# A change to a kernel

A Trainium2 kernel in raw Bass. Each change is traced through the code before it is run; then its result is given, and at the end why.

## The kernel

This version passes the check below. Parts that the changes do not touch are left out, as marked.

~~~python
from contextlib import ExitStack
import numpy as np
import concourse.bass as bass
from concourse import mybir
F32 = mybir.dt.float32
BF16 = mybir.dt.bfloat16
I32 = mybir.dt.int32
ALU = mybir.AluOpType
ACT = mybir.ActivationFunctionType
AX = mybir.AxisListType
P = 128
S = 256
HEADS = 16
# ... lines 14 to 16 left out
WIN = 17
ROWS = S // 16 + 2
# ... lines 19 to 62 left out
    at, cols, parts = {}, 0, []
# ... lines 64 to 67 left out
        at[name] = (cols, a.shape[1])
# ... lines 69 to 74 left out
        self.sem, self.per = nc.alloc_semaphore(name=name), per
    def at(self, t, k):
        return t * self.per + k
class Chain:
    def __init__(self, eng, steps, t):
        self.eng, self.steps, self.t, self.n = eng, steps, t, 0
    def did(self, ins):
        self.n += 1
        ins.then_inc(self.steps.sem, 1)
    def settle(self):
        self.eng.wait_ge(self.steps.sem, self.steps.at(self.t, self.n))
    def end(self):
        assert self.n == self.steps.per, (self.n, self.steps.per)
def network(nc, ins, out):
    NB = ins["L0_attn_x"].shape[0]
# ... lines 90 to 92 left out
    with ctx:
        def sb(name, shape, dt=F32):
            return ctx.enter_context(nc.sbuf_tensor(name, shape, dt))
        bank = [ctx.enter_context(nc.psum_tensor(f"bank{i}", [P, 512], F32)) for i in range(8)]
# ... lines 97 to 106 left out
        mix = sb("mix", [P, HEADS, 8])
# ... lines 108 to 130 left out
        with nc.cleanup_on_exit():
            stored = Signal(nc, "stored")
            with nc.Block() as block:
                @block.sync
                def _(sp):
                    xv = x_all[:, :].rearrange("p (t d) -> p t d", d=P)
                    half = NB
# ... lines 138 to 140 left out
def setup(nc, ins, g):
    wt, const, bias_row, ones_row, col, c = (g[k] for k in ("wt", "const", "bias_row", "ones_row", "col", "c"))
    bank, wqx, er_win, mix, wd2, x_all = (g[k] for k in ("bank", "wqx", "er_win", "mix", "wd2", "x_all"))
    with ExitStack() as ctx:
        def sb(name, shape, dt=F32):
            return ctx.enter_context(nc.sbuf_tensor(name, shape, dt))
# ... lines 147 to 156 left out
        loaded, x_in, prepared, turned, moved, chain = (Signal(nc, n) for n in (
# ... lines 158 to 197 left out
        with nc.Block() as block:
            @block.sync
            def _(sp):
# ... lines 201 to 203 left out
                for par in range(2):
                    for i in range(8):
                        rows = slice(64 * par + 8 * i, 64 * par + 8 * i + 8)
# ... lines 207 to 213 left out
            def _(dve):
# ... lines 215 to 242 left out
                for b in range(7):
                    lo, hi = 4 * b, min(4 * b + 4, NWT)
                    dve.wait_ge(turned.sem, b + 1)
# ... lines 246 to 263 left out
                dve.tensor_copy(er_rev[:, :], bank[6][:, :]).then_inc(er_ready.sem, 1)
            @block.tensor
            def _(pe):
                pe.wait_ge(prepared.sem, 1)
                for b in range(7):
                    lo, hi = 4 * b, min(4 * b + 4, NWT)
                    for k in range(lo, hi):
                        rows = 8 if k == GW1 else P
                        last = pe.transpose(bank[b][:, (k - lo) * P:(k - lo) * P + rows], raw[0:rows, k, :],
                                            c("ident")[0:rows, 0:rows])
                    last.then_inc(turned.sem, 1)
                pe.matmul(bank[7][:, 0:HEADS], c("spread_heads")[0:HEADS, :], thT[:, :], start=True, stop=True).then_inc(small_ps.sem, 1)
# ... lines 276 to 289 left out
def norm_stats(dve, g, ln, t):
    n, x = ln["n"], x_tiles(g, t, ln["n"])
    ch = Chain(dve, ln["steps"], t)
# ... lines 293 to 301 left out
    ch.did(dve.scalar_tensor_tensor(out=ln["var"][:, :], in0=ln["apart"][:, :], scalar=P / 4, in1=ln["mv"][:, :, 1], op0=ALU.mult, op1=ALU.add))
# ... lines 303 to 305 left out
def norm_apply(dve, g, ln, t):
    n, x = ln["n"], x_tiles(g, t, ln["n"])
    dve.wait_ge(ln["rstd_ready"].sem, ln["rstd_ready"].at(t, 1))
    for k in range(n):
        dve.tensor_scalar(ln["xn"][:, k, :], x[:, k, :], ln["mean"][:, k:k + 1], ln["rstd"][:, k:k + 1],
                          ALU.subtract, ALU.mult).then_inc(ln["xn_ready"].sem, 1)
def norm_vector(dve, g, ln, t):
    norm_stats(dve, g, ln, t)
    norm_apply(dve, g, ln, t)
def norm_pool(pool, ln, t):
    pool.wait_ge(ln["var_ready"].sem, ln["var_ready"].at(t, 1))
    pool.tensor_tensor(ln["rstd"][:, :], ln["var"][:, :], ln["power"][:, :], ALU.pow).then_inc(ln["rstd_ready"].sem, 1)
def norm_pool_setup(pool, ln):
    pool.memset(ln["power"][:, :], -0.5).then_inc(ln["power_set"].sem, 1)
    pool.wait_ge(ln["power_set"].sem, 1)
def turn_tokens(pe, g, ln, ps, signal, t):
    for k in range(ln["n"]):
        pe.wait_ge(ln["xn_ready"].sem, ln["xn_ready"].at(t, k + 1))
        last = pe.transpose(ps[:, k * P:(k + 1) * P], ln["xn"][:, k, :], g["c"]("ident"))
    last.then_inc(signal.sem, 1)
def add_bias(pe, g, out, row, stop):
    return pe.matmul(out, g["ones_row"][:, :], g["bias_row"][:, row * P:(row + 1) * P], start=False, stop=stop)
def each_turn(eng, n, turn):
    if n > 1:
        with eng.Fori(0, n - 1) as t:
            turn(t, t + 1)
    turn(n - 1, None)
def ffn0(nc, g, NB, pre):
    N = 4
    with ExitStack() as ctx:
        sb = lambda name, shape, dt=F32: ctx.enter_context(nc.sbuf_tensor(name, shape, dt))
        ln = norm_parts(nc, sb, pre, N)
        xT = sb(pre + "xT", [P, N * P])
        y = sb(pre + "y", [P, N, P])
        xT_ps, xT_ready, y_ps, chain = Signal(nc, pre + "xT_ps"), Signal(nc, pre + "xT_ready"), Signal(nc, pre + "y_ps"), Signal(nc, pre + "chain", 2)
        turned, prod = g["bank"][0], g["bank"][1]
        turns = NB * 2 // N
        with nc.Block() as block:
            @block.vector
            def _(dve):
                def turn(t, nxt):
                    ch = Chain(dve, chain, t)
                    if nxt is not None:
                        norm_stats(dve, g, ln, nxt)
                    dve.wait_ge(y_ps.sem, y_ps.at(t, 1))
                    ch.did(dve.tensor_scalar(y[:, :, :], prod[:, :].rearrange("p (k d) -> p k d", d=P), 100.0, -100.0, ALU.min, ALU.max))
                    if nxt is not None:
                        norm_apply(dve, g, ln, nxt)
                    ch.settle()
                    x = x_tiles(g, t, N)
                    ch.did(dve.scalar_tensor_tensor(out=x, in0=y[:, :, :], scalar=0.5, in1=x, op0=ALU.mult, op1=ALU.add))
                    ch.settle()
                    ch.end()
# ... lines 359 to 366 left out
            def _(act):
                with act.Fori(0, turns) as t:
                    act.wait_ge(xT_ps.sem, xT_ps.at(t, 1))
                    act.copy(xT[:, :], turned[:, :]).then_inc(xT_ready.sem, 1)
            @block.tensor
            def _(pe):
                def turn(t, nxt):
                    pe.wait_ge(xT_ready.sem, xT_ready.at(t, 1))
                    for k in range(N):
                        pe.matmul(prod[:, k * P:(k + 1) * P], xT[:, k * P:(k + 1) * P], g["wt"][:, WF0, :], start=True, stop=False)
                        last = add_bias(pe, g, prod[:, k * P:(k + 1) * P], B_F0, True)
                    last.then_inc(y_ps.sem, 1)
                    if nxt is not None:
                        turn_tokens(pe, g, ln, turned, xT_ps, nxt)
                turn_tokens(pe, g, ln, turned, xT_ps, 0)
                each_turn(pe, turns, turn)
def ffn1(nc, g, NB, pre):
    N, E = 4, 8
    with ExitStack() as ctx:
        sb = lambda name, shape, dt=F32: ctx.enter_context(nc.sbuf_tensor(name, shape, dt))
        ln = norm_parts(nc, sb, pre, N)
        xT = sb(pre + "xT", [P, N * P])
# ... lines 389 to 392 left out
        xT_ps, xT_ready, gate_ps = Signal(nc, pre + "xT_ps"), Signal(nc, pre + "xT_ready"), Signal(nc, pre + "gate_ps")
        y_ps = Signal(nc, pre + "y_ps", N)
        y_free = Signal(nc, pre + "y_free", N)
        chain = Signal(nc, pre + "chain", E * N)
        routing = Signal(nc, pre + "routing", 6)
        turned, gate = g["bank"][0], g["bank"][1]
# ... lines 399 to 401 left out
        with nc.Block() as block:
# ... lines 403 to 439 left out
            def _(act):
                with act.Fori(0, turns) as t:
                    act.wait_ge(xT_ps.sem, xT_ps.at(t, 1))
                    act.copy(xT[:, :], turned[:, :]).then_inc(xT_ready.sem, 1)
            @block.tensor
            def _(pe):
                def gates(t):
                    pe.wait_ge(xT_ready.sem, xT_ready.at(t, 1))
# ... lines 448 to 450 left out
                def turn(t, nxt):
                    for k in range(N):
                        pe.wait_ge(y_free.sem, y_free.at(t, k + 1))
                        for half in range(2):
                            last = pe.matmul(y_banks[k % 2][half][:, :], xT[:, k * P:(k + 1) * P],
                                             g["wt"][:, WE1 + 4 * half:WE1 + 4 * half + 4, :].rearrange("p e d -> p (e d)"), start=True, stop=True)
                        last.then_inc(y_ps.sem, 1)
                    if nxt is not None:
                        turn_tokens(pe, g, ln, turned, xT_ps, nxt)
                        gates(nxt)
# ... lines 461 to 476 left out
def ffn2(nc, g, NB, pre):
    N, E = 4, 16
    NP = E // 2 + 1
    with ExitStack() as ctx:
        sb = lambda name, shape, dt=F32: ctx.enter_context(nc.sbuf_tensor(name, shape, dt))
        ln = norm_parts(nc, sb, pre, N)
        xT_new = sb(pre + "xT_new", [P, N * P])
        xT = sb(pre + "xT", [P, N * P])
        prob = sb(pre + "prob", [P, N, E])
# ... lines 486 to 503 left out
        chain = Signal(nc, pre + "chain", 2 * NP - 1)
# ... lines 505 to 512 left out
        with nc.Block() as block:
            @block.vector
            def _(dve):
# ... lines 516 to 531 left out
                def second(ch):
# ... lines 533 to 538 left out
                    dve.tensor_tensor(weight[:, :, :], prob[:, :, :], one2[:, :, :], ALU.mult).then_inc(s["weight_ready"].sem, 1)
# ... lines 540 to 595 left out
                dve.memset(parts[:, :, :, :], 0.0).then_inc(s["cleared"].sem, 1)
# ... lines 597 to 603 left out
                dve.wait_ge(s["cleared"].sem, 1)
# ... lines 605 to 613 left out
            def _(act):
                def x_in(t):
                    act.wait_ge(s["xT_ps"].sem, s["xT_ps"].at(t, 1))
                    act.copy(xT_new[:, :], misc[:, :]).then_inc(s["xT_ready"].sem, 1)
# ... lines 618 to 620 left out
                def adopt(t):
                    act.wait_ge(s["xT_ready"].sem, s["xT_ready"].at(t, 1))
                    act.copy(xT[:, :], xT_new[:, :]).then_inc(s["adopted"].sem, 1)
                def turn(t, nxt):
                    for j in range(NP):
                        act.wait_ge(pair_ps.sem, pair_ps.at(t, j + 1))
                        if j >= 2:
                            act.wait_ge(hid_ready.sem, hid_ready.at(t, j - 1))
                        act.activation(th[:, j % 2, :], gb[j % 2][:, :], ACT.Tanh, scale=0.5).then_inc(tanhed.sem, 1)
                        if nxt is not None:
                            if j == 2:
                                x_in(nxt)
                            if j == 4:
                                exponentials(nxt)
                    if nxt is not None:
                        adopt(nxt)
# ... lines 637 to 641 left out
            def _(pe):
                def logits(t):
                    pe.wait_ge(s["xT_ready"].sem, s["xT_ready"].at(t, 1))
# ... lines 645 to 660 left out
                def turn(t, nxt):
                    pe.wait_ge(s["adopted"].sem, s["adopted"].at(t, 1))
                    pe.wait_ge(s["wT_ready"].sem, s["wT_ready"].at(t, 1))
                    for j in range(NP):
# ... lines 665 to 673 left out
                        pe.matmul(ub[j % 2][:, :], wu, xT[:, :], start=True, stop=True).then_inc(pair_ps.sem, 1)
# ... lines 675 to 689 left out
def ffn3(nc, g, NB, pre):
    N, NH = 4, 3
    with ExitStack() as ctx:
        sb = lambda name, shape, dt=F32: ctx.enter_context(nc.sbuf_tensor(name, shape, dt))
        ln = norm_parts(nc, sb, pre, N)
        xT = sb(pre + "xT", [P, N * P])
        th = sb(pre + "th", [P, NH, N * P])
        hid = sb(pre + "hid", [P, NH, N * P])
        xT_ps, xT_ready = Signal(nc, pre + "xT_ps"), Signal(nc, pre + "xT_ready")
        part_ps, tanhed, hid_ready, down_ps = (Signal(nc, pre + n, NH) for n in ("part_ps", "tanhed", "hid_ready", "down_ps"))
        chain = Signal(nc, pre + "chain", NH)
# ... lines 701 to 704 left out
        with nc.Block() as block:
# ... lines 706 to 731 left out
            def _(act):
                def x_in(t):
                    act.wait_ge(xT_ps.sem, xT_ps.at(t, 1))
                    act.copy(xT[:, :], misc[:, :]).then_inc(xT_ready.sem, 1)
                def turn(t, nxt):
                    for j in range(NH):
                        act.wait_ge(part_ps.sem, part_ps.at(t, j + 1))
                        act.activation(th[:, j, :], gb[j][:, :], ACT.Tanh, scale=0.5).then_inc(tanhed.sem, 1)
                    if nxt is not None:
                        x_in(nxt)
# ... lines 742 to 744 left out
            def _(pe):
                def turn(t, nxt):
                    pe.wait_ge(xT_ready.sem, xT_ready.at(t, 1))
                    for j in range(NH):
                        pe.matmul(gb[j][:, :], g["wt"][:, WG3 + j, :], xT[:, :], start=True, stop=True)
                        pe.matmul(ub[j][:, :], g["wt"][:, WU3 + j, :], xT[:, :], start=True, stop=True).then_inc(part_ps.sem, 1)
                    if nxt is not None:
                        turn_tokens(pe, g, ln, misc, xT_ps, nxt)
                    pe.wait_ge(added.sem, added.at(t, 1))
                    for j in range(NH):
                        pe.wait_ge(hid_ready.sem, hid_ready.at(t, j + 1))
                        for k in range(N):
                            last = pe.matmul(acc[:, k * P:(k + 1) * P], hid[:, j, k * P:(k + 1) * P], g["wt"][:, WD3 + j, :],
                                             start=(j == 0 and k == 0), stop=(j == NH - 1), skip_group_check=True)
                        last.then_inc(down_ps.sem, 1)
                turn_tokens(pe, g, ln, misc, xT_ps, 0)
                each_turn(pe, turns, turn)
def att2(nc, g, NB, pre):
    N = 2
    with ExitStack() as ctx:
        sb = lambda name, shape, dt=F32: ctx.enter_context(nc.sbuf_tensor(name, shape, dt))
        ln = norm_parts(nc, sb, pre, N)
        xT = sb(pre + "xT", [P, S])
# ... lines 768 to 770 left out
        prob = sb(pre + "prob", [P, N, S])
# ... lines 772 to 776 left out
        chain = Signal(nc, pre + "chain", 3)
        turned, qk_b, v_b, score_b, probT_b, out_b = g["bank"][0:6]
        with nc.Block() as block:
            @block.vector
            def _(dve):
                def values_in(t):
                    dve.wait_ge(s["v_ps"].sem, s["v_ps"].at(t, 1))
                    dve.tensor_copy(v[:, :, :], v_b[:, 0:N * P].rearrange("p (k d) -> p k d", d=P)).then_inc(s["v_ready"].sem, 1)
                def turn(t, nxt):
# ... lines 786 to 789 left out
                    dve.tensor_reduce(low[:, :], score_b[:, :].rearrange("p (k j) -> p k j", j=S), AX.X, ALU.max, negate=True).then_inc(s["low_ready"].sem, 1)
# ... lines 791 to 795 left out
                    dve.wait_ge(s["out_ps"].sem, s["out_ps"].at(t, 1))
# ... lines 797 to 812 left out
            def _(act):
                def x_in(t):
                    act.wait_ge(s["xT_ps"].sem, s["xT_ps"].at(t, 1))
                    act.copy(xT[:, :], turned[:, 0:S]).then_inc(s["xT_ready"].sem, 1)
                def queries_and_keys(t):
                    act.wait_ge(s["qk_ps"].sem, s["qk_ps"].at(t, 1))
                    act.copy(qk[:, :, :], qk_b[:, :].rearrange("p (a i) -> p a i", a=2)).then_inc(s["qk_ready"].sem, 1)
                def turn(t, nxt):
                    act.wait_ge(s["low_ready"].sem, s["low_ready"].at(t, 1))
                    for k in range(N):
                        act.activation(prob[:, k, :], score_b[:, k * S:(k + 1) * S], ACT.Exp, bias=low[:, k:k + 1],
                                       accum_out=total[:, k:k + 1]).then_inc(s["exped"].sem, 1)
                    if nxt is not None:
                        x_in(nxt)
                    act.wait_ge(s["probT_ps"].sem, s["probT_ps"].at(t, 1))
                    act.copy(probT[:, :, :], probT_b[:, :].rearrange("p (k i) -> p k i", k=N)).then_inc(s["probT_ready"].sem, 1)
                    if nxt is not None:
                        queries_and_keys(nxt)
# ... lines 831 to 834 left out
            def _(pe):
                def project(t):
                    pe.wait_ge(s["xT_ready"].sem, s["xT_ready"].at(t, 1))
# ... lines 838 to 842 left out
                    last.then_inc(s["v_ps"].sem, 1)
                def turn(t, nxt):
# ... lines 845 to 862 left out
                    last.then_inc(s["out_ps"].sem, 1)
# ... lines 864 to 866 left out
def att0(nc, g, NB, pre):
    N, U, R = 2, S // 8, S // 16
    with ExitStack() as ctx:
        sb = lambda name, shape, dt=F32: ctx.enter_context(nc.sbuf_tensor(name, shape, dt))
        ln = norm_parts(nc, sb, pre, N)
        xT = sb(pre + "xT", [P, S])
# ... lines 873 to 880 left out
        prob = sb(pre + "prob", [P, 2, 2, S])
        probT = sb(pre + "probT", [P, N, HEADS, S])
        oT = sb(pre + "oT", [P, S])
# ... lines 884 to 889 left out
        bank = g["bank"]
        turned, qk_b, score_b, flip_b, o_b = bank[0], bank[1], bank[2:4], bank[4:6], bank[6]
        v_b, out_b = turned[:, S:2 * S], o_b[:, S:2 * S]
        qx_b = (bank[7], score_b[0])
        c = g["c"]
        def flipped(r, j):
            src = flip_b[r % 2][:, :].rearrange("p (k j h i) -> p k j h i", k=2, j=N, i=8)[:, :, j, :, :]
            dst = probT[:, j, :, 16 * r:16 * r + 16].rearrange("p h (k i) -> p k h i", k=2)
            return dst, src
        with nc.Block() as block:
            @block.vector
            def _(dve):
                def steps_in(t):
                    for w in range(4):
                        dve.wait_ge(qx_ps.sem, qx_ps.at(t, w + 1))
                        for m in range(2):
                            hp = 2 * w + m
                            for par in range(2):
                                rows = slice(64 * par, 64 * par + 64)
# ... lines 909 to 913 left out
                def values_in(t):
                    dve.wait_ge(s["proj_ps"].sem, s["proj_ps"].at(t, 1))
                    for n in range(N):
                        last = dve.tensor_copy(v[:, n, :].rearrange("p (h c) -> p h c", h=HEADS)[:, :, 0:DK],
                                               v_b[:, n * P:(n + 1) * P].rearrange("p (h d) -> p h d", d=DK))
                    last.then_inc(s["v_ready"].sem, 1)
                def turn(t, nxt):
# ... lines 921 to 948 left out
                    dve.wait_ge(s["out_ps"].sem, s["out_ps"].at(t, 1))
                    x = x_tiles(g, t, N)
                    dve.tensor_tensor(x, out_b.rearrange("p (k d) -> p k d", d=P), x, ALU.add).then_inc(s["added"].sem, 1)
                dve.memset(q_steps[:, :, :, :], 0.0).then_inc(s["cleared"].sem, 1)
                dve.memset(v[:, :, :], 0.0).then_inc(s["cleared"].sem, 1)
                dve.wait_ge(s["cleared"].sem, 2)
# ... lines 955 to 970 left out
                def turn(t, nxt):
                    if nxt is not None:
                        norm_pool(pool, ln, nxt)
                        heads_in(nxt, t)
# ... lines 975 to 979 left out
            def _(act):
                def x_in(t):
                    act.wait_ge(s["xT_ps"].sem, s["xT_ps"].at(t, 1))
                    act.copy(xT[:, :], turned[:, 0:S]).then_inc(s["xT_ready"].sem, 1)
                def queries_in(t):
                    act.wait_ge(s["proj_ps"].sem, s["proj_ps"].at(t, 1))
                    act.activation(q[:, :], qk_b[:, 0:S], ACT.Identity, bias=g["col"][:, 8:9]).then_inc(s["q_ready"].sem, 1)
                def keys_in(t):
                    act.activation(k[:, :], qk_b[:, S:2 * S], ACT.Identity, bias=g["col"][:, 9:10]).then_inc(s["k_ready"].sem, 1)
                def turn(t, nxt):
                    for r in range(R + 2):
# ... lines 991 to 997 left out
                        if r >= 2:
                            act.wait_ge(probT_ps.sem, probT_ps.at(t, r - 1))
                            act.copy(*flipped(r - 2, 0)).then_inc(moved_act.sem, 1)
# ... lines 1001 to 1008 left out
                    act.copy(oT[:, :], o_b[:, 0:S]).then_inc(s["oT_ready"].sem, 1)
# ... lines 1010 to 1014 left out
            def _(pe):
                def project(t):
                    pe.wait_ge(s["xT_ready"].sem, s["xT_ready"].at(t, 1))
# ... lines 1018 to 1029 left out
                def scores(t, r):
                    if r >= 2:
                        pe.wait_ge(exped.sem, exped.at(t, 2 * (r - 1)))
                    if r == 0:
                        pe.wait_ge(s["k_ready"].sem, s["k_ready"].at(t, 1))
# ... lines 1035 to 1052 left out
                def turn(t, nxt):
# ... lines 1054 to 1077 left out
                    pe.wait_ge(s["oT_ready"].sem, s["oT_ready"].at(t, 1))
# ... lines 1079 to 1081 left out
                    last.then_inc(s["out_ps"].sem, 1)
                pe.wait_ge(s["cleared"].sem, 2)
# ... lines 1084 to 1089 left out
def att3(nc, g, NB, pre):
    N = 2
    with ExitStack() as ctx:
        sb = lambda name, shape, dt=F32: ctx.enter_context(nc.sbuf_tensor(name, shape, dt))
        ln = norm_parts(nc, sb, pre, N)
        xT = sb(pre + "xT", [P, S])
# ... lines 1096 to 1108 left out
        oT = sb(pre + "oT", [P, S])
# ... lines 1110 to 1117 left out
        bank = g["bank"]
        turned, qk_b, swap_b, o_b, num_b, den_b = bank[0], bank[1], bank[2], bank[3], bank[4:6], bank[6:8]
        v_b = turned[:, S:2 * S]
        c = g["c"]
        flat = lambda a: a[:, :, :].rearrange("p a i -> p (a i)")
        with nc.Block() as block:
            @block.vector
            def _(dve):
# ... lines 1126 to 1138 left out
                def values_in(t):
                    dve.wait_ge(s["v_ps"].sem, s["v_ps"].at(t, 1))
                    for n in range(N):
                        last = dve.tensor_scalar(v[:, n, :].rearrange("p (h c) -> p h c", h=HEADS)[:, :, 0:DK],
                                                 v_b[:, n * P:(n + 1) * P].rearrange("p (h d) -> p h d", d=DK), -1.0, None, ALU.mult)
                    last.then_inc(s["v_ready"].sem, 1)
                def turn(t, nxt):
                    for h in range(HEADS):
# ... lines 1147 to 1157 left out
                        if nxt is not None:
                            if h == 0:
                                norm_vector(dve, g, ln, nxt)
# ... lines 1161 to 1168 left out
                    if nxt is not None:
                        dve.wait_ge(w_used.sem, w_used.at(t, HEADS))
                        values_in(nxt)
                    dve.wait_ge(s["out_ps"].sem, s["out_ps"].at(t, 1))
                    x = x_tiles(g, t, N)
                    dve.tensor_tensor(x, swap_b[:, 0:N * P].rearrange("p (k d) -> p k d", d=P), x, ALU.add).then_inc(added.sem, 1)
                dve.memset(v[:, :, :], 0.0).then_inc(s["cleared"].sem, 1)
                dve.wait_ge(s["cleared"].sem, 1)
                norm_vector(dve, g, ln, 0)
# ... lines 1178 to 1180 left out
                values_in(0)
                each_turn(dve, NB, turn)
            @block.gpsimd
            def _(pool):
                def picks(t, before):
                    pool.wait_ge(s["rot_ready"].sem, s["rot_ready"].at(t, 1))
                    for b in range(4):
                        hs = slice(4 * b, 4 * b + 4)
                        pick = c("head_of")[:, hs].unsqueeze(2).broadcast_to([P, 4, S])
                        if before is not None:
                            pool.wait_ge(num_ps.sem, num_ps.at(before, 4 * b + 4))
                        for kind, src in ((0, feat), (1, rot)):
                            pool.tensor_tensor(k_pick[:, kind, hs, :], src[:, 1:2, :].broadcast_to([P, 4, S]), pick, ALU.mult).then_inc(pick_ready.sem, 1)
                def turn(t, nxt):
                    if nxt is not None:
                        norm_pool(pool, ln, nxt)
                        picks(nxt, t)
                norm_pool_setup(pool, ln)
                norm_pool(pool, ln, 0)
                picks(0, None)
                each_turn(pool, NB, turn)
            @block.scalar
            def _(act):
                def x_in(t):
                    act.wait_ge(s["xT_ps"].sem, s["xT_ps"].at(t, 1))
                    act.copy(xT[:, :], turned[:, 0:S]).then_inc(s["xT_ready"].sem, 1)
                def linear(t):
                    act.wait_ge(s["qk_ps"].sem, s["qk_ps"].at(t, 1))
                    for a in range(2):
                        act.activation(lin[:, a, :], qk_b[:, a * S:(a + 1) * S], ACT.Identity, bias=g["col"][:, 10 + a:11 + a]).then_inc(lin_ready.sem, 1)
# ... lines 1211 to 1213 left out
                def queries(t):
                    act.wait_ge(s["feat_ready"].sem, s["feat_ready"].at(t, 1))
                    act.copy(q[:, 0, :], feat[:, 0, :]).then_inc(q_ready.sem, 1)
                    act.wait_ge(s["rot_ready"].sem, s["rot_ready"].at(t, 1))
                    act.copy(q[:, 1, :], rot[:, 0, :]).then_inc(q_ready.sem, 1)
                def turn(t, nxt):
                    for h in range(HEADS):
# ... lines 1221 to 1228 left out
                        if nxt is not None:
                            if h == 3:
                                x_in(nxt)
# ... lines 1232 to 1235 left out
                    if nxt is not None:
                        act.wait_ge(num_ps.sem, num_ps.at(t, HEADS))
                        queries(nxt)
                    act.wait_ge(w_used.sem, w_used.at(t, HEADS))
                    act.copy(oT[:, :], o_b[:, 0:S]).then_inc(s["oT_ready"].sem, 1)
                act.add_instruction(mybir.InstLoadActFuncSet(name=nc.get_next_instruction_name(), act_func_set_id=6))
                x_in(0)
                linear(0)
                exponentials(0)
                queries(0)
                each_turn(act, NB, turn)
            @block.tensor
            def _(pe):
                def project(t):
                    pe.wait_ge(s["xT_ready"].sem, s["xT_ready"].at(t, 1))
                    for a in range(2):
                        last = pe.matmul(qk_b[:, a * S:(a + 1) * S], g["wqkv3"][:, a * P:(a + 1) * P], xT[:, :], start=True, stop=True)
                    last.then_inc(s["qk_ps"].sem, 1)
                    for n in range(N):
                        pe.matmul(v_b[:, n * P:(n + 1) * P], xT[:, n * P:(n + 1) * P], g["wqkv3"][:, 2 * P:3 * P], start=True, stop=False)
                        last = add_bias(pe, g, v_b[:, n * P:(n + 1) * P], B_V3, True)
                    last.then_inc(s["v_ps"].sem, 1)
# ... lines 1258 to 1276 left out
                def turn(t, nxt):
# ... lines 1278 to 1280 left out
                    for h in range(HEADS):
                        if h + 1 < HEADS:
                            weights(t, h + 1)
                        values(t, h)
                        if nxt is not None:
                            if h == 2:
                                turn_tokens(pe, g, ln, turned, s["xT_ps"], nxt)
                            if h == 3:
                                project(nxt)
                            if h == 7:
                                swap(nxt)
                    if nxt is not None:
                        pe.wait_ge(s["rot_ready"].sem, s["rot_ready"].at(nxt, 1))
                    pe.wait_ge(s["oT_ready"].sem, s["oT_ready"].at(t, 1))
                    for n in range(N):
                        pe.matmul(swap_b[:, n * P:(n + 1) * P], oT[:, n * P:(n + 1) * P], g["wout3"][:, :], start=True, stop=False)
                        last = add_bias(pe, g, swap_b[:, n * P:(n + 1) * P], B_O3, True)
                    last.then_inc(s["out_ps"].sem, 1)
                pe.wait_ge(s["cleared"].sem, 1)
                turn_tokens(pe, g, ln, turned, s["xT_ps"], 0)
                project(0)
                swap(0)
                each_turn(pe, NB, turn)
def att1(nc, g, NB, pre):
    N, B, H, D = 2, 4, 16, 64
    U, KEYS, BK = 8, 3 * WIN, 6 * WIN
    G = H // 2
    with ExitStack() as ctx:
        sb = lambda name, shape, dt=F32: ctx.enter_context(nc.sbuf_tensor(name, shape, dt))
        ln = norm_parts(nc, sb, pre, N)
        xT = sb(pre + "xT", [P, ROWS, WIN])
        q = sb(pre + "q", [P, G, B * U, 4, 8])
        k = sb(pre + "k", [P, G, ROWS * WIN])
        v = sb(pre + "v", [BK, 2, H * D])
        masked = sb(pre + "masked", [P, 2, U, KEYS])
        moved = sb(pre + "moved", [P, U, KEYS])
        ex = sb(pre + "ex", [P, U, KEYS])
        low = sb(pre + "low", [P, U])
        total = sb(pre + "total", [P, U])
        prob = sb(pre + "prob", [P, 4 * (2 * BK + WIN)])
        mixed = sb(pre + "mixed", [BK, H, U, 8])
        oT = sb(pre + "oT", [P, G, S + 4])
        s = {n: Signal(nc, pre + n) for n in ("xT_ps", "xT_ready", "first_ps", "first_ready", "out_ps", "cleared", "out_read")}
        q_ps, q_act, q_dve = (Signal(nc, pre + n, G // 2) for n in ("q_ps", "q_act", "q_dve"))
        k_ps, k_ready = Signal(nc, pre + "k_ps", G), Signal(nc, pre + "k_ready", G)
        v_ps, v_act, v_dve, score_ps, masked_ready, low_ready, moved_ready, exped, prob_ready, pv_ps, oT_ready = (
            Signal(nc, pre + n, B) for n in ("v_ps", "v_act", "v_dve", "score_ps", "masked_ready", "low_ready", "moved_ready",
                                             "exped", "prob_ready", "pv_ps", "oT_ready"))
# ... lines 1329 to 1357 stand in the diff
                            dve.wait_ge(pv_ps.sem, pv_ps.at(t, b - 1))
                        dve.tensor_copy(v[:, b % 2, 0:512], v_b[0][0:BK, :]).then_inc(v_dve.sem, 1)
                        dve.wait_ge(score_ps.sem, score_ps.at(t, b + 1))
                        dve.tensor_tensor(masked[:, b % 2, :, :], score_b[:, 0:U * KEYS].rearrange("p (u k) -> p u k", k=KEYS),
# ... lines 1362 to 1367 stand in the diff
                        ch.did(dve.reciprocal(total[:, :], total[:, :]))
                        ch.settle()
                        if b >= 1:
                            dve.wait_ge(mix_ps.sem, mix_ps.at(t, 2 * b))
                        place = prob[:, :].rearrange("p (r c) -> p r c", r=4)[:, :, 0:2 * BK].rearrange("p r (u k) -> p r u k", u=2)[:, :, :, 0:KEYS]
# ... lines 1373 to 1437 stand in the diff
                        last = pe.matmul(v_b[half][0:BK, :], xT[:, 4 * b:4 * b + 6, :].rearrange("p r k -> p (r k)"),
                                         wv[:, 512 * half:512 * half + 512], start=True, stop=True)
                    last.then_inc(v_ps.sem, 1)
                    if b >= 1:
                        pe.wait_ge(masked_ready.sem, masked_ready.at(t, b))
                    for u in range(U):
                        row = 4 * b + u // 2
                        for gp in range(G):
                            four = gp // 2
                            last = pe.matmul(score_b[32 * four:32 * four + 32, u * KEYS:(u + 1) * KEYS],
# ... lines 1448 to 1496 stand in the diff
                        dst = out_ps[:, n * P:(n + 1) * P]
                        for gp in range(G):
# ... lines 1499 to 1504 stand in the diff
        'L2_ffn_Wu', 'L2_ffn_Wd', 'L2_ffn_Sg', 'L2_ffn_Su', 'L2_ffn_Sd', 'L3_attn_w_qkv', 'L3_attn_b_qkv',
        'L3_attn_w_out', 'L3_attn_b_out', 'L3_ffn_w_gate', 'L3_ffn_w_up', 'L3_ffn_w_down']
def kernel(**inputs):
    import numpy as _np
    import concourse.bacc as _bacc
    from concourse import mybir as _mybir
    from concourse.bass_utils import run_bass_kernel_spmd as _run
    nc = _bacc.Bacc("TRN2", target_bir_lowering=False, num_devices=1)
    arrays, aps = {}, {}
    for name in _INS + ["const"]:
        a = CONST if name == "const" else _np.ascontiguousarray(inputs[name])
        arrays[f"in_{name}_dram"] = a
        aps[name] = nc.dram_tensor(f"in_{name}_dram", a.shape, _mybir.dt.from_np(a.dtype), kind="ExternalInput").ap()
    shape = tuple(inputs["L0_attn_x"].shape)
    out = nc.dram_tensor("out_0_dram", shape, F32, kind="ExternalOutput").ap()
    network(nc, aps, out)
    r = _run(nc, [arrays], core_ids=[0])
    return r.results[0]["out_0_dram"]
~~~

## The check

Each version is built for the chip and then run in the instruction-level simulator with its race detector on. The run must end, and the outputs must be finite and agree with the reference within bounds. A version can fail by a data race, a semaphore race, a deadlock, NaN or inf, wrong values, a read of memory that it has not written, or a refusal by the build. The simulator fills memory that was never written with NaN and refuses most reads of bytes that still belong to an earlier tile.

## Change 1, to the kernel above

~~~diff
--- before.py
+++ after.py
@@ -1329,29 +1329,25 @@
         mix_ps, mixed_ready = Signal(nc, pre + "mix_ps", 2 * B), Signal(nc, pre + "mixed_ready", 2 * B)
         chain = Signal(nc, pre + "chain", 2 * B + 1)
         bank = g["bank"]
-        turned, qk_b, v_b, score_b, mix_b = bank[0], bank[1:3], bank[3:5], bank[5], bank[6:8]
+        turned, pv_b, v_b, score_b, mix_b = bank[0], bank[1:3], bank[3:5], bank[5], bank[6:8]
         out_ps = turned[:, S:2 * S]
         c = g["c"]
         window = c("window").rearrange("p (f u k) -> p f u k", f=2, u=U)
         def query_block(gp, half):
             rows = slice(D * half, D * half + D)
-            src = qk_b[(gp // 2) % 2][rows, (gp % 2) * S:(gp % 2 + 1) * S].rearrange("p (u i) -> p u i", i=8)
+            src = v_b[(gp // 2) % 2][rows, (gp % 2) * S:(gp % 2 + 1) * S].rearrange("p (u i) -> p u i", i=8)
             return q[rows, gp, :, 2 * (gp % 2) + half, :], src
         with nc.Block() as block:
             @block.vector
             def _(dve):
-                dve.memset(q[:, :, :, :, :].rearrange("p a b c d -> p (a b c d)"), 0.0).then_inc(s["cleared"].sem, 1)
-                dve.memset(prob[:, :], 0.0).then_inc(s["cleared"].sem, 1)
-                dve.memset(xT[:, :, :], 0.0).then_inc(s["cleared"].sem, 1)
-                dve.wait_ge(s["cleared"].sem, 3)
-                with dve.Fori(0, NB) as t:
-                    ch = Chain(dve, chain, t)
-                    norm_vector(dve, g, ln, t)
+                def queries_in(t):
                     for w in range(G // 2):
                         dve.wait_ge(q_ps.sem, q_ps.at(t, w + 1))
                         dve.wait_ge(q_act.sem, q_act.at(t, w + 1))
                         dve.tensor_copy(*query_block(2 * w + 1, 0))
                         dve.tensor_copy(*query_block(2 * w + 1, 1)).then_inc(q_dve.sem, 1)
+                def turn(t, nxt):
+                    ch = Chain(dve, chain, t)
                     for b in range(B):
                         dve.wait_ge(v_ps.sem, v_ps.at(t, b + 1))
                         if b >= 2:
@@ -1362,6 +1358,10 @@
                                           window[:, min(b, 1), :, :], ALU.add).then_inc(masked_ready.sem, 1)
                         dve.wait_ge(masked_ready.sem, masked_ready.at(t, b + 1))
                         dve.tensor_reduce(low[:, :], masked[:, b % 2, :, :], AX.X, ALU.max, negate=True).then_inc(low_ready.sem, 1)
+                        if nxt is not None and b == 0:
+                            norm_stats(dve, g, ln, nxt)
+                        if nxt is not None and b == 1:
+                            norm_apply(dve, g, ln, nxt)
                         dve.wait_ge(exped.sem, exped.at(t, b + 1))
                         ch.did(dve.tensor_reduce(total[:, :], ex[:, :, :], AX.X, ALU.add))
                         ch.settle()
@@ -1373,65 +1373,117 @@
                         dve.tensor_tensor(place, ex[:, :, :].rearrange("p (r u) k -> p r u k", u=2),
                                           total[:, :].rearrange("p (r u) -> p r u", u=2).unsqueeze(3).broadcast_to([P, 4, 2, KEYS]),
                                           ALU.mult).then_inc(prob_ready.sem, 1)
+                    if nxt is not None:
+                        queries_in(nxt)
                     dve.wait_ge(s["out_ps"].sem, s["out_ps"].at(t, 1))
                     x = x_tiles(g, t, N)
                     ch.did(dve.tensor_tensor(x, out_ps.rearrange("p (k d) -> p k d", d=P), x, ALU.add))
                     ch.settle()
                     ch.end()
+                dve.memset(q[:, :, :, :, :].rearrange("p a b c d -> p (a b c d)"), 0.0).then_inc(s["cleared"].sem, 1)
+                dve.memset(prob[:, :], 0.0).then_inc(s["cleared"].sem, 1)
+                dve.memset(xT[:, :, :], 0.0).then_inc(s["cleared"].sem, 1)
+                dve.wait_ge(s["cleared"].sem, 3)
+                norm_vector(dve, g, ln, 0)
+                queries_in(0)
+                each_turn(dve, NB, turn)
             @block.gpsimd
             def _(pool):
-                norm_pool_setup(pool, ln)
-                with pool.Fori(0, NB) as t:
-                    norm_pool(pool, ln, t)
+                def turn(t, nxt):
                     for b in range(B):
                         pool.wait_ge(low_ready.sem, low_ready.at(t, b + 1))
                         if b >= 1:
                             pool.wait_ge(exped.sem, exped.at(t, b))
                         pool.tensor_tensor(moved[:, :, :], masked[:, b % 2, :, :], low[:, :].unsqueeze(2).broadcast_to([P, U, KEYS]),
                                            ALU.add).then_inc(moved_ready.sem, 1)
+                        if nxt is not None and b == 0:
+                            norm_pool(pool, ln, nxt)
+                norm_pool_setup(pool, ln)
+                norm_pool(pool, ln, 0)
+                each_turn(pool, NB, turn)
             @block.scalar
             def _(act):
-                act.wait_ge(s["cleared"].sem, 3)
-                with act.Fori(0, NB) as t:
+                def x_in(t):
                     act.wait_ge(s["xT_ps"].sem, s["xT_ps"].at(t, 1))
                     act.copy(xT[:, 2:ROWS - 1, 1:WIN], turned[:, 1:1 + 16 * 15].rearrange("p (r k) -> p r k", k=16))
                     act.copy(xT[:, ROWS - 1, 1:WIN - 1], turned[:, 241:S])
                     act.copy(xT[:, :, 0], turned[:, 0:1].broadcast_to([P, ROWS])).then_inc(s["xT_ready"].sem, 1)
-                    for w in range(G // 2):
+                def queries_in(t, ws):
+                    for w in ws:
                         act.wait_ge(q_ps.sem, q_ps.at(t, w + 1))
                         act.copy(*query_block(2 * w, 0))
                         act.copy(*query_block(2 * w, 1)).then_inc(q_act.sem, 1)
+                def keys_in(t):
                     for gp in range(G):
                         act.wait_ge(k_ps.sem, k_ps.at(t, gp + 1))
-                        act.copy(k[:, gp, :], qk_b[gp % 2][:, 0:ROWS * WIN]).then_inc(k_ready.sem, 1)
+                        act.copy(k[:, gp, :], v_b[gp % 2][:, 0:ROWS * WIN]).then_inc(k_ready.sem, 1)
+                def first_in(t):
                     act.wait_ge(s["first_ps"].sem, s["first_ps"].at(t, 1))
                     act.copy(oT[:, :, 0], turned[:, 0:G]).then_inc(s["first_ready"].sem, 1)
-                    def values_in(b):
-                        act.wait_ge(v_ps.sem, v_ps.at(t, b + 1))
-                        if b >= 2:
-                            act.wait_ge(pv_ps.sem, pv_ps.at(t, b - 1))
-                        act.copy(v[:, b % 2, 512:1024], v_b[1][0:BK, :]).then_inc(v_act.sem, 1)
-                    values_in(0)
+                def values_in(t, b):
+                    act.wait_ge(v_ps.sem, v_ps.at(t, b + 1))
+                    if b >= 2:
+                        act.wait_ge(pv_ps.sem, pv_ps.at(t, b - 1))
+                    act.copy(v[:, b % 2, 512:1024], v_b[1][0:BK, :]).then_inc(v_act.sem, 1)
+                def turn(t, nxt):
+                    values_in(t, 0)
                     for b in range(B):
                         act.wait_ge(moved_ready.sem, moved_ready.at(t, b + 1))
                         if b >= 1:
                             act.wait_ge(prob_ready.sem, prob_ready.at(t, b))
                         act.activation(ex[:, :, :], moved[:, :, :], ACT.Exp).then_inc(exped.sem, 1)
                         if b + 1 < B:
-                            values_in(b + 1)
+                            values_in(t, b + 1)
+                        if nxt is not None and b == 2:
+                            x_in(nxt)
+                        if nxt is not None and b == 3:
+                            queries_in(nxt, (0, 1))
                         for half in range(2):
                             act.wait_ge(mix_ps.sem, mix_ps.at(t, 2 * b + half + 1))
                             if b >= 1 and half == 0:
                                 act.wait_ge(pv_ps.sem, pv_ps.at(t, b))
                             act.copy(mixed[:, :, 4 * half:4 * half + 4, :].rearrange("p g u i -> p u g i"),
                                      mix_b[half][0:BK, :].rearrange("p (u g i) -> p u g i", u=4, i=8)).then_inc(mixed_ready.sem, 1)
+                        if nxt is not None and b == 3:
+                            queries_in(nxt, (2, 3))
                         act.wait_ge(pv_ps.sem, pv_ps.at(t, b + 1))
-                        act.copy(oT[:, :, 1 + 64 * b:65 + 64 * b], qk_b[b % 2][:, :].rearrange("p (g i) -> p g i", g=G)).then_inc(oT_ready.sem, 1)
+                        act.copy(oT[:, :, 1 + 64 * b:65 + 64 * b], pv_b[b % 2][:, :].rearrange("p (g i) -> p g i", g=G)).then_inc(oT_ready.sem, 1)
+                    if nxt is not None:
+                        keys_in(nxt)
+                        first_in(nxt)
+                act.wait_ge(s["cleared"].sem, 3)
+                x_in(0)
+                queries_in(0, range(G // 2))
+                keys_in(0)
+                first_in(0)
+                each_turn(act, NB, turn)
             @block.tensor
             def _(pe):
                 wq, wk, wv = (g["wqkv1"][:, a * H * D:(a + 1) * H * D] for a in range(3))
+                def queries(t, ws):
+                    for w in ws:
+                        if w >= 2:
+                            pe.wait_ge(q_dve.sem, q_dve.at(t, w - 1))
+                        for m in range(2):
+                            gp = 2 * w + m
+                            last = pe.matmul(v_b[w % 2][:, m * S:(m + 1) * S], wq[:, gp * P:(gp + 1) * P], xT[:, 2:ROWS, 1:WIN], start=True, stop=True)
+                        last.then_inc(q_ps.sem, 1)
+                def keys(t):
+                    for gp in range(G):
+                        if gp < 2:
+                            pe.wait_ge(q_dve.sem, q_dve.at(t, G // 2 - 1 + gp))
+                        else:
+                            pe.wait_ge(k_ready.sem, k_ready.at(t, gp - 1))
+                        pe.matmul(v_b[gp % 2][:, 0:ROWS * WIN], wk[:, gp * P:(gp + 1) * P], xT[:, :, :].rearrange("p r k -> p (r k)"),
+                                  start=True, stop=True).then_inc(k_ps.sem, 1)
+                def first_token(t):
+                    for gp in range(G):
+                        last = pe.matmul(turned[:, gp:gp + 1], wv[:, gp * P:(gp + 1) * P], xT[:, 0, 0:1], start=True, stop=True)
+                    last.then_inc(s["first_ps"].sem, 1)
                 def values_and_scores(t, b):
-                    if b >= 1:
+                    if b == 0:
+                        pe.wait_ge(k_ready.sem, k_ready.at(t, G))
+                    else:
                         pe.wait_ge(v_act.sem, v_act.at(t, b))
                         pe.wait_ge(v_dve.sem, v_dve.at(t, b))
                     for half in range(2):
@@ -1448,49 +1500,42 @@
                                              q[:, gp, U * b + u, :, :].rearrange("p h i -> p (h i)"), k[:, gp, WIN * row:WIN * row + KEYS],
                                              start=(gp % 2 == 0), stop=(gp % 2 == 1))
                     last.then_inc(score_ps.sem, 1)
-                pe.wait_ge(s["cleared"].sem, 3)
-                with pe.Fori(0, NB) as t:
-                    turn_tokens(pe, g, ln, turned, s["xT_ps"], t)
-                    pe.wait_ge(s["xT_ready"].sem, s["xT_ready"].at(t, 1))
-                    for w in range(G // 2):
-                        if w >= 2:
-                            pe.wait_ge(q_dve.sem, q_dve.at(t, w - 1))
-                        for m in range(2):
-                            gp = 2 * w + m
-                            last = pe.matmul(qk_b[w % 2][:, m * S:(m + 1) * S], wq[:, gp * P:(gp + 1) * P], xT[:, 2:ROWS, 1:WIN], start=True, stop=True)
-                        last.then_inc(q_ps.sem, 1)
-                    for gp in range(G):
-                        if gp < 2:
-                            pe.wait_ge(q_dve.sem, q_dve.at(t, G // 2 - 1 + gp))
-                        else:
-                            pe.wait_ge(k_ready.sem, k_ready.at(t, gp - 1))
-                        pe.matmul(qk_b[gp % 2][:, 0:ROWS * WIN], wk[:, gp * P:(gp + 1) * P], xT[:, :, :].rearrange("p r k -> p (r k)"),
-                                  start=True, stop=True).then_inc(k_ps.sem, 1)
-                    for gp in range(G):
-                        last = pe.matmul(turned[:, gp:gp + 1], wv[:, gp * P:(gp + 1) * P], xT[:, 0, 0:1], start=True, stop=True)
-                    last.then_inc(s["first_ps"].sem, 1)
-                    pe.wait_ge(k_ready.sem, k_ready.at(t, G))
-                    values_and_scores(t, 0)
+                def mixing(t, b):
+                    pe.wait_ge(prob_ready.sem, prob_ready.at(t, b + 1))
+                    for half in range(2):
+                        if b >= 1:
+                            pe.wait_ge(mixed_ready.sem, mixed_ready.at(t, 2 * b - 1 + half))
+                        for u in range(4 * half, 4 * half + 4):
+                            last = pe.matmul(mix_b[half][0:BK, (u % 4) * P:(u % 4 + 1) * P], prob[:, u * BK:(u + 1) * BK],
+                                             g["mix"][:, :, :].rearrange("p g i -> p (g i)"), start=True, stop=True)
+                        last.then_inc(mix_ps.sem, 1)
+                def weigh_values(t, b):
+                    pe.wait_ge(mixed_ready.sem, mixed_ready.at(t, 2 * b + 2))
+                    pe.wait_ge(v_act.sem, v_act.at(t, b + 1))
+                    pe.wait_ge(v_dve.sem, v_dve.at(t, b + 1))
+                    if b >= 2:
+                        pe.wait_ge(oT_ready.sem, oT_ready.at(t, b - 1))
+                    for h in range(H):
+                        last = pe.matmul(pv_b[b % 2][D * (h % 2):D * (h % 2) + D, (h // 2) * 64:(h // 2) * 64 + 64], v[:, b % 2, h * D:(h + 1) * D],
+                                         mixed[:, h, :, :].rearrange("p u i -> p (u i)"), start=True, stop=True)
+                    last.then_inc(pv_ps.sem, 1)
+                def turn(t, nxt):
                     for b in range(B):
                         if b + 1 < B:
                             values_and_scores(t, b + 1)
-                        pe.wait_ge(prob_ready.sem, prob_ready.at(t, b + 1))
-                        for half in range(2):
-                            if b >= 1:
-                                pe.wait_ge(mixed_ready.sem, mixed_ready.at(t, 2 * b - 1 + half))
-                            for u in range(4 * half, 4 * half + 4):
-                                last = pe.matmul(mix_b[half][0:BK, (u % 4) * P:(u % 4 + 1) * P], prob[:, u * BK:(u + 1) * BK],
-                                                 g["mix"][:, :, :].rearrange("p g i -> p (g i)"), start=True, stop=True)
-                            last.then_inc(mix_ps.sem, 1)
-                        pe.wait_ge(mixed_ready.sem, mixed_ready.at(t, 2 * b + 2))
-                        pe.wait_ge(v_act.sem, v_act.at(t, b + 1))
-                        pe.wait_ge(v_dve.sem, v_dve.at(t, b + 1))
-                        if b >= 2:
-                            pe.wait_ge(oT_ready.sem, oT_ready.at(t, b - 1))
-                        for h in range(H):
-                            last = pe.matmul(qk_b[b % 2][D * (h % 2):D * (h % 2) + D, (h // 2) * 64:(h // 2) * 64 + 64], v[:, b % 2, h * D:(h + 1) * D],
-                                             mixed[:, h, :, :].rearrange("p u i -> p (u i)"), start=True, stop=True)
-                        last.then_inc(pv_ps.sem, 1)
+                        if nxt is not None and b == 2:
+                            turn_tokens(pe, g, ln, turned, s["xT_ps"], nxt)
+                        if nxt is not None and b == 3:
+                            pe.wait_ge(s["xT_ready"].sem, s["xT_ready"].at(nxt, 1))
+                            pe.wait_ge(v_act.sem, v_act.at(t, B))
+                            pe.wait_ge(v_dve.sem, v_dve.at(t, B))
+                            queries(nxt, (0, 1))
+                        mixing(t, b)
+                        if nxt is not None and b == 3:
+                            queries(nxt, (2, 3))
+                        weigh_values(t, b)
+                    if nxt is not None:
+                        keys(nxt)
                     pe.wait_ge(oT_ready.sem, oT_ready.at(t, B))
                     pe.wait_ge(s["first_ready"].sem, s["first_ready"].at(t, 1))
                     for n in range(N):
@@ -1499,6 +1544,17 @@
                             pe.matmul(dst, oT[:, gp, n * P:(n + 1) * P], g["wout1"][:, gp, :], start=(gp == 0), stop=False)
                         last = add_bias(pe, g, dst, B_O1, True)
                     last.then_inc(s["out_ps"].sem, 1)
+                    if nxt is not None:
+                        first_token(nxt)
+                        values_and_scores(nxt, 0)
+                pe.wait_ge(s["cleared"].sem, 3)
+                turn_tokens(pe, g, ln, turned, s["xT_ps"], 0)
+                pe.wait_ge(s["xT_ready"].sem, s["xT_ready"].at(0, 1))
+                queries(0, range(G // 2))
+                keys(0)
+                first_token(0)
+                values_and_scores(0, 0)
+                each_turn(pe, NB, turn)
 _INS = ['L0_attn_x', 'L0_attn_Wq', 'L0_attn_bq', 'L0_attn_Wk', 'L0_attn_bk', 'L0_attn_Wv', 'L0_attn_bv', 'L0_attn_Wo',
         'L0_attn_bo', 'L0_attn_Er', 'L0_ffn_weights', 'L0_ffn_scale', 'L0_ffn_bias', 'L1_attn_w_qkv', 'L1_attn_w_out',
         'L1_attn_b_out', 'L1_attn_w_th', 'L1_ffn_gate_w', 'L1_ffn_expert_w', 'L2_attn_W_qkv', 'L2_ffn_Wr', 'L2_ffn_Wg',
~~~

### Trace

1. The diff, hunk by hunk (all in `att1`; G = 8, B = 4, S = 256).
- Hunk 1: `bank[1:3]` becomes `pv_b`. `query_block` reads `v_b` (banks 3, 4). DVE gains `queries_in` and `turn`.
- Hunk 2: DVE runs `norm_stats(nxt)` at b = 0 and `norm_apply(nxt)` at b = 1.
- Hunk 3: DVE runs `queries_in(nxt)` before the residual add. Pool runs `norm_pool(nxt)` at b = 0. ACT runs `x_in(nxt)` at b = 2, `queries_in(nxt)` at b = 3, `keys_in` and `first_in` at the end. PE query and key matmuls write `v_b`.
- Hunk 4: PE `turn` transposes into bank 0 at b = 2, projects next queries at b = 3 and next keys after the loop.
- Hunk 5: `first_token(nxt)` and `values_and_scores(nxt, 0)` follow the output matmuls; a prologue is added.

2. Does the prologue read only written bytes? PE writes queries w = 0..3 into banks 3, 4, 3, 4. At w = 2 it waits for `q_dve >= 1`, and DVE copied only after `q_act >= 1`, so both readers of bank 3 are done. Keys gp = 0, 1 wait for `q_dve` 3, 4; gp = 2..7 wait for `k_ready` 1..6. Values at b = 0 wait for `k_ready.at(t, G)` = 8. Each key output is 18 × 17 = 306 columns, inside one bank. ACT and PE keep `wait_ge(s["cleared"].sem, 3)`. Closed.

3. Do the new waits form a cycle at b = 3 of turn 0?
- PE waits for `xT_ready >= 2`. ACT gives it at its b = 2, after `exped` 3 and `values_in(0, 3)` (`v_ps >= 4`); it needs `xT_ps >= 2`. PE issued both signals at its b = 2.
- PE waits for `v_dve >= 4`. DVE reaches b = 3 after `prob_ready` 3 and needs `pv_ps >= 2`, given at PE b = 1.
- ACT b = 3: exp, `queries_in(1, (0, 1))` needs `q_ps` 5, 6, issued before `mixing(0, 3)`.
- PE `queries(1, (2, 3))` waits for `q_dve` 5, 6. DVE reaches `queries_in(1)` after `prob_ready` 4 and needs `q_act` 5, 6, which ACT gives before its mix waits.
- `weigh_values(0, 3)` needs `mixed_ready >= 8`, given by ACT before `queries_in(1, (2, 3))`.
- `keys(1)` gp = 2 needs `k_ready >= 9`. ACT reaches `keys_in(1)` after `pv_ps >= 4`.
- `first_in(1)` needs `first_ps >= 2`; PE issues it after waits on `oT_ready >= 4` and `first_ready >= 1`, both already given.
No cycle appears. In the last turn `nxt` is `None` and these blocks drop out on all four engines alike.

4. Norm buffers. Does `norm_apply(1)` overwrite `xn` under the turn 0 transposes? It follows the DVE wait on `v_ps`, whose matmuls followed `xT_ready >= 1`. Pool reaches `norm_pool(nxt)` after `low_ready` 1, and `var_ready` follows from DVE with no wait on Pool at b = 0 before `exped`. ACT's exp needs only `moved_ready` 1, issued earlier. `norm_apply` waits on `rstd_ready`. The body of `norm_stats` is partly left out. The printed lines show no gap.

5. SBUF operands rewritten early.
- `xT`: `x_in(1)` follows `v_ps >= 4`, which sits on the last matmul of turn 0 that reads `xT`. The Trainium skill, "PSUM — Partial Sum Buffer", states that matmuls start and complete in program order, so earlier readers are covered.
- `q`, `k`: ACT's copies follow exp at b = 3, which descends from `score_ps >= 4` through DVE and Pool. Ordered.
- `oT[:, :, 0]`: `first_in(1)` waits for `first_ps >= 2`, incremented by a matmul after the output matmuls that read `oT`. Safe by the same matmul order.
- Banks 3, 4 at b = 3: `v_act >= 4` and `v_dve >= 4` precede the query matmuls.

6. Bank 0 holds `turned[:, 0:256]` and `out_ps = turned[:, S:2 * S]`. Are its users still apart? The same skill page states that two engines on one bank and quadrant at once collide, also on disjoint columns and also read against read.
- `turn_tokens(1)` at PE b = 2 writes columns 0:256. In turn 1 it follows `mixed_ready`, after ACT's `first_in(1)`, and `prob_ready` of turn 1, after DVE's add of turn 0 and its `ch.settle()`. Ordered.
- `x_in(1)` reads bank 0 and finishes (`xT_ready >= 2`) before the output matmuls. Ordered.
- End of turn 0 on PE: `last.then_inc(s["out_ps"].sem, 1)`, then directly `first_token(nxt)`, which has no wait. It issues eight `pe.matmul(turned[:, gp:gp + 1], ...)` into bank 0, all 128 partitions.
- DVE: `dve.wait_ge(s["out_ps"].sem, s["out_ps"].at(t, 1))`, then `dve.tensor_tensor(x, out_ps.rearrange(...), x, ALU.add)` reads bank 0, columns 256:512, all 128 partitions.

7. Does anything order that DVE read against `first_token(1)`? Both are released by the same event, `out_ps` reaching 1. The add increments `chain` only, and only DVE waits on `chain`. `first_token` increments `first_ps`, which ACT alone waits on. The signal `out_read` is declared, but none of the printed lines increments or waits on it. The lines between the `first_ready` wait and `add_bias` are all printed, and they lie before the `out_ps` increment, so they could not wait for the add. The removed PE loop began each trip with `turn_tokens`, which waits on `xn_ready` of trip t + 1; DVE gave that only after the add and `ch.settle()`. That wait ordered every later bank 0 write, and the change moved it to b = 2. The PE write and the DVE read of bank 0 are now unordered in every turn with a `nxt`.

8. A second pair follows. `first_in(1)` has ACT read `turned[:, 0:G]` after `first_ps >= 2`, with no wait on DVE's add. ACT and DVE can read bank 0 together. The `start=True` of `first_token` clears written-bits over bank 0 but no data, and the output group is finished, so the values of `out_ps` are not changed by that alone.

9. Remaining place: `values_and_scores(1, 0)` writes `score_b` with no `masked_ready` wait at b = 0. It follows `prob_ready >= 4`, which DVE gave after its read of `score_b`. `v[:, 0]` for turn 1 is written after `v_ps >= 5`, later than all `weigh_values` of turn 0. No SBUF tensor is added.

10. Weighing. No deadlock or unwritten read was found. The missing order in step 7 holds on every schedule whenever NB > 1 and is met first at the end of turn 0; step 8 comes just after. NB is not printed, and the accesses touch disjoint columns, so the failure depends on the detector working by bank. The forecast is a PSUM bank conflict on bank 0 between `first_token(1)` and the residual add.

Verdict before the run: it fails with a data race (chance of passing: 22 in 100).

### Result

The version failed with a data race.

~~~text
PsumBankConflict: PSUM bank conflict (core 0): DVE READ(bank0) and the earlier PE WRITE(bank0) both use PSUM bank 0, partitions 0-31, and nothing orders them: the earlier instruction is PE instruction #6859 and engine DVE is only synchronized with PE instructions through #6851.
Prior Instruction I-3761 :  PE Matmult out=[dt.float32@bank0_set+7:[[512, 128], [1, 1]]] in=[dt.float32@att1_4_xT_set:[[306, 128], [1, 1]], dt.float32@wqkv1_set+2944:[[3072, 128], [1, 128]]] start_tensor_calc=True stop_tensor_calc=True tile_size=(128, 128) tile_position=(0, 0)  update:S[att1_4_first_ps]++1
Current Instruction I-2849 : DVE TensorTensor out=[dt.float32@x_all_set:R[DVE_tmp_2854][[8192, 128], [1, 256]]] in=[dt.float32@bank0_set+256:[[512, 128], [1, 256]], dt.float32@x_all_set:R[DVE_tmp_2854][[8192, 128], [1, 256]]] op=AluOpType.add  update:S[att1_4_chain]++1
~~~

## Trying a fix

Step 7 found this. PE instruction #6859 is the `first_ps` matmul, the last of `first_token`; DVE's `out_ps` read is synchronized only through #6851, eight earlier. PE must wait for the add's `chain` increment, number 2 * B + 1, which also orders step 8's ACT read.

~~~diff
--- before.py
+++ after.py
@@ -1546,4 +1546,5 @@
                     last.then_inc(s["out_ps"].sem, 1)
                     if nxt is not None:
+                        pe.wait_ge(chain.sem, chain.at(t, 2 * B + 1))
                         first_token(nxt)
                         values_and_scores(nxt, 0)
~~~

The wait puts DVE's bank 0 read before `first_token(nxt)`, and through `first_ps` before ACT's `first_in(nxt)`. The count holds: two increments per b plus the add make 2 * B + 1, and DVE settles the add before it increments `chain` again. No cycle appears, since the add needs only `out_ps` and query signals already issued. The remaining risk is a second conflict hidden behind this first one, perhaps in the left-out lines; it looks small. Chance of passing: 88 in 100.

The patched version passed the check.

The run confirms that the wait orders the bank 0 accesses; the patched version was not run on a chip. The patch cures the fault and keeps the change. It gives up the overlap of the add with `first_token(nxt)` and, not needed for bank 0, with `values_and_scores(nxt, 0)`, which stands behind the same wait. Putting that call before the wait would keep its overlap, but no run tested it.

## Why change 1 failed

The rule comes from the Trainium skill, "PSUM — Partial Sum Buffer": two engines on one bank and quadrant at once collide, even on disjoint columns. Before the change, the wait on `xn_ready` at the head of each PE trip protected these lines.

On a chip, overlapping accesses would do harm: that page reports a collision error and mostly wrong data for the reader (not run).

The trace in hindsight. Steps 6 and 7 decided it. One sentence of step 7 is inexact: `out_ps` releases only the add, while `first_token` waits on nothing and simply follows the output matmuls in PE order. The conclusion of step 7 holds. The result settles both doubts of step 10: a turn with `nxt` runs, so NB > 1, and the detector works by bank. The message does not name the turn; turn 0 is likely. The second pair of step 8, ACT's `first_in` against the add, was not reported; in the patched version it is ordered through PE, since `first_ps` comes after the wait on `chain`. Step 4 rested on the left-out body of `norm_stats`, and the counts in step 3 on the left-out default of `per` in `Signal`.

To carry over. When work for the next turn is moved into the current turn, list the accesses of other engines to each PSUM bank and quadrant that the moved work touches, disjoint columns included, and check that semaphore waits, directly or through a third engine, order each pair. Check in particular the waits that used to stand at the head of the old loop.
